# Shorter layer tail: the last tile pair's sums split over two PSUM banks, with the VectorE end-of-layer steps gathered into the last pair's step

A Trainium2 kernel in raw Bass, reviewed for correctness before it was run.

## The reference

~~~python
import numpy as np
import jax
import jax.numpy as jnp
def _softmax(x, axis=-1):
    return jax.nn.softmax(x, axis=axis)
def _gelu(x):
    return jax.nn.gelu(x, approximate=True)
def _silu(x):
    return jax.nn.silu(x)
def _sigmoid(x):
    return jax.nn.sigmoid(x)
def _layernorm(x, axis=-1, eps=1e-05):
    m = jnp.mean(x, axis=axis, keepdims=True)
    v = jnp.var(x, axis=axis, keepdims=True)
    return (x - m) / jnp.sqrt(v + eps)
def _scatter_add(tgt, idx, src, axis=0):
    return tgt.at[idx].add(src)
def _segment_sum(src, seg, n):
    return jax.ops.segment_sum(src, seg, n)
kernel_name = 'mk_gnn_resnorm_d1_gnn_r16_c835c6'
def setup_inputs(seed: int=0):
    np.random.seed(seed)
    _w = jnp.asarray
    def _rec_inputs():
        import jax
        import jax.numpy as jnp
        _gk = jax.random.key(seed)
        x = -0.0006008 + 1.001 * jax.random.normal(jax.random.fold_in(_gk, 1), (6250, 256), jnp.float32)
        src = jax.random.randint(jax.random.fold_in(_gk, 2), (100000,), 0, 6250, jnp.int32)
        dst = jnp.minimum((6250 * jax.random.uniform(jax.random.fold_in(_gk, 3), (100000,)) ** 2.0).astype(jnp.int32), 99999)
        _o = jnp.argsort(dst, stable=True)
        src = src[_o]
        dst = dst[_o]
        edge_attr_32 = 0.000398968 + 1.00027 * jax.random.normal(jax.random.fold_in(_gk, 11), (100000, 32), jnp.float32)
        edge_type_3 = jax.random.randint(jax.random.fold_in(_gk, 13), (100000,), 0, 3, jnp.int32)
        return (x, src, dst, edge_attr_32, edge_type_3)
    x, src, dst, edge_attr_32, edge_type_3 = _rec_inputs()
    def _L0_gnn_setup():
        import jax, jax.numpy as jnp
        import numpy as np
        N_NODES = 625
        N_EDGES = 10000
        D = 256
        NUM_REL = 3
        NUM_DISTS = 32
        N_LAYERS = 3
        def _gcn_forward(x, edge_index, edge_type, edge_attr, weights, roots, biases, edge_w, edge_b):
            n = x.shape[0]
            src, dst = (edge_index[0], edge_index[1])
            ew = edge_attr @ edge_w + edge_b
            rel_masks = [(edge_type == i).astype(x.dtype) for i in range(NUM_REL)]
            inv_cnt = [1.0 / jnp.maximum(jax.ops.segment_sum(m, dst, num_segments=n), 1.0) for m in rel_masks]
            for l in range(N_LAYERS):
                residual = x
                msg = jax.nn.relu(x[src] * ew)
                out = jnp.zeros((n, D), dtype=x.dtype)
                for i in range(NUM_REL):
                    h = jax.ops.segment_sum(msg * rel_masks[i][:, None], dst, num_segments=n)
                    h = h * inv_cnt[i][:, None]
                    out = out + h @ weights[l, i]
                out = out + x @ roots[l] + biases[l]
                x = residual + jax.nn.relu(out)
            return x
        key = jax.random.key(seed)
        ks = jax.random.split(key, 12)
        s = 1.0 / np.sqrt(D)
        inp = {'x': jax.random.normal(ks[0], (N_NODES, D), dtype=jnp.float32), 'edge_index': jax.random.randint(ks[1], (2, N_EDGES), 0, N_NODES, dtype=jnp.int32), 'edge_type': jax.random.randint(ks[2], (N_EDGES,), 0, NUM_REL, dtype=jnp.int32), 'edge_attr': jax.random.normal(ks[3], (N_EDGES, NUM_DISTS), dtype=jnp.float32), 'weights': jax.random.normal(ks[4], (N_LAYERS, NUM_REL, D, D), dtype=jnp.float32) * s, 'roots': jax.random.normal(ks[5], (N_LAYERS, D, D), dtype=jnp.float32) * s, 'biases': jax.random.normal(ks[6], (N_LAYERS, D), dtype=jnp.float32) * 0.01, 'edge_w': jax.random.normal(ks[7], (NUM_DISTS, D), dtype=jnp.float32) * (1.0 / np.sqrt(NUM_DISTS)), 'edge_b': jax.random.normal(ks[8], (D,), dtype=jnp.float32) * 0.01}
        return inp
    _L0_gnn_all = _L0_gnn_setup()
    _L0_gnn_in = {k: v for k, v in _L0_gnn_all.items() if k in ('weights', 'roots', 'biases', 'edge_w', 'edge_b')}
    del _L0_gnn_all
    return {'x': x, 'src': src, 'dst': dst, 'edge_attr_32': edge_attr_32, 'edge_type_3': edge_type_3, 'L0_gnn_weights': _L0_gnn_in['weights'], 'L0_gnn_roots': _L0_gnn_in['roots'], 'L0_gnn_biases': _L0_gnn_in['biases'], 'L0_gnn_edge_w': _L0_gnn_in['edge_w'], 'L0_gnn_edge_b': _L0_gnn_in['edge_b']}
def reference(x, src, dst, edge_attr_32, edge_type_3, L0_gnn_weights, L0_gnn_roots, L0_gnn_biases, L0_gnn_edge_w, L0_gnn_edge_b):
    import jax
    import jax.numpy as jnp
    def _L0_gnn_ref(x, edge_index, edge_type, edge_attr, weights, roots, biases, edge_w, edge_b):
        import jax, jax.numpy as jnp
        import numpy as np
        N_NODES = 625
        N_EDGES = 10000
        D = 256
        NUM_REL = 3
        NUM_DISTS = 32
        N_LAYERS = 3
        def _gcn_forward(x, edge_index, edge_type, edge_attr, weights, roots, biases, edge_w, edge_b):
            n = x.shape[0]
            src, dst = (edge_index[0], edge_index[1])
            ew = edge_attr @ edge_w + edge_b
            rel_masks = [(edge_type == i).astype(x.dtype) for i in range(NUM_REL)]
            inv_cnt = [1.0 / jnp.maximum(jax.ops.segment_sum(m, dst, num_segments=n), 1.0) for m in rel_masks]
            for l in range(N_LAYERS):
                residual = x
                msg = jax.nn.relu(x[src] * ew)
                out = jnp.zeros((n, D), dtype=x.dtype)
                for i in range(NUM_REL):
                    h = jax.ops.segment_sum(msg * rel_masks[i][:, None], dst, num_segments=n)
                    h = h * inv_cnt[i][:, None]
                    out = out + h @ weights[l, i]
                out = out + x @ roots[l] + biases[l]
                x = residual + jax.nn.relu(out)
            return x
        return _gcn_forward(x, edge_index, edge_type, edge_attr, weights, roots, biases, edge_w, edge_b)
    edge_index = jnp.stack([src, dst])
    x = _layernorm(x + _L0_gnn_ref(x, edge_index, edge_type_3, edge_attr_32, L0_gnn_weights, L0_gnn_roots, L0_gnn_biases, L0_gnn_edge_w, L0_gnn_edge_b), axis=-1)
    return x
_drawn_inputs = setup_inputs
def setup_inputs(seed=0):
    import zlib
    import numpy as np
    out = dict(_drawn_inputs(seed))
    spreads = {}
    factors = {'L0_gnn_biases': 8.0, 'L0_gnn_edge_b': 8.0}
    for name, (base, spread) in spreads.items():
        noise = np.random.default_rng([zlib.crc32(name.encode()), seed]).standard_normal(out[name].shape)
        drawn = base * np.exp(spread * noise) if base else spread * noise
        out[name] = jnp.asarray(drawn.astype(out[name].dtype))
    for name, factor in factors.items():
        out[name] = (out[name] * factor).astype(out[name].dtype)
    return out
~~~

## The kernel before

This version passed the check below.

Parts that the change does not touch are left out, as marked.

~~~python
import concourse.bass as bass
from concourse import mybir
from contextlib import ExitStack
def head_tile(g):
    return 4 * g + 2 if g < 195 else 0
def quad(j):
    return (j - 2) // 4 if j >= 2 else 195
def plan():
    rest = [g for g in range(195) if not 7 <= g < 22]
    order = [rest[i // 2] if i % 2 == 0 else rest[-1 - i // 2] for i in range(len(rest))]
    order += list(range(7, 22)) + [195]
    place = [4 * order.index(quad(j)) + j - head_tile(quad(j)) for j in range(782)]
    def tile(node, way):
        u = min(1.0, max(0.0, node / 6250.0)) ** 0.5
        return min(782.0, max(0.0, 781.25 * u + way * 6 * (100000 * u * (1 - u)) ** 0.5 / 128))
    spans = [(int(tile(128 * k - 32, -1)) if k else 0, min(782, int(tile(128 * (k + 1), 1)) + 1)) for k in range(49)]
    ready = sorted((max(place[a:b]) // 2 + 3, k) for k, (a, b) in enumerate(spans))
    starts, last = [], -4
    for i, (q, k) in enumerate(ready):
        q = max(q, last + 6)
        q += q % 2 if q < 390 else 0
        starts.append(q)
        last = q
    first = []
    for g in range(196):
# ... lines 26 to 45 left out
def gnn_program(nc, x_in, src, dst, edge_attr, edge_type, weights, roots, biases, edge_w, edge_b,
                src_t, dst_t, typ_t, head, head7, head4, due, out):
    F32, F32R, BF16, I32 = mybir.dt.float32, mybir.dt.float32r, mybir.dt.bfloat16, mybir.dt.int32
    ALU = mybir.AluOpType
    ACT = mybir.ActivationFunctionType
    AX = mybir.AxisListType
    DVE = mybir.EngineType.DVE
    N, E, D, R, L = 6250, 100000, 256, 3, 3
    NT = 782
    LAST = E - 128 * (NT - 1)
    NP = NT // 2
    CH = 7
    CL = NT - 128 * (CH - 1)
    WN = 32
    WK = WN * R
    ACC = N * R + WK
    NB = 49
    NLAST = N - 128 * (NB - 1)
    NG = NQ = 196
    XR, SR, TR, AR = 12, 8, 3, 6
    XB, XT, TB = 4, 2, 4
    PAD = 1000000
    BR = 196
    HW = 12
    HIGH = -4096
    x1 = nc.dram_tensor("x1", (N, D), F32).ap()
    x2 = nc.dram_tensor("x2", (N, D), F32).ap()
    attr_t = nc.dram_tensor("attr_t", (NG, 64, 512), F32).ap()
    HR = 128 * R * NB
    sums = nc.dram_tensor("sums", (HR + 128, D), F32).ap()
# ... lines 76 to 85 left out
    with ctx:
        def sb(name, shape, dt=F32):
            return ctx.enter_context(nc.sbuf_tensor(name, shape, dt))
        def sem(name):
            return ctx.enter_context(nc.semaphore(name))
# ... lines 91 to 99 left out
        S = sb("S", [128, SR, WK])
        at = sb("at", [128, TR, 512], F32R)
        hs = sb("hs", [128, 3, 4, 64])
        W = sb("W", [128, 8, D])
# ... lines 104 to 136 left out
        HZ = (128 * R * NB + 128) // 2 * D // 128
# ... lines 138 to 141 left out
        for i, k in enumerate(later):
            clear_step[max(1 + i, 2 * reach[k] - 12)] = k
        assert early == [0, 1, 2, 3] + list(range(early[4], NB)) and len(clear_step) == len(later)
        assert all(P0 >= 384 * 4 and P0 + 4 * NT + 2 * D <= 384 * early[4] for k in early)
        assert [clear_step[q] for q in sorted(clear_step)] == later
        assert all(q < 2 * reach[k] for q, k in clear_step.items())
# ... lines 148 to 151 left out
        bank = [ctx.enter_context(nc.psum_tensor(f"bank{i}", [128, 512], F32)) for i in range(8)]
        pE = bank[0:2]
        pA = bank[2:4]
        pT = bank[4]
        pH = bank[5]
# ... lines 157 to 160 left out
        s_hd, s_br = sem("s_hd"), sem("s_br")
        s_pf, s_pt, s_pc, s_wsb = (sem(n) for n in ("s_pf", "s_pt", "s_pc", "s_wsb"))
        s_ch = sem("s_ch")
        s_z0 = sem("s_z0")
        s_flag = sem("s_flag")
        s_g = sems("s_g", XR)
        s_e, s_m, s_r, s_S, s_sc, s_acc = (sem(n) for n in ("s_e", "s_m", "s_r", "s_S", "s_sc", "s_acc"))
        s_an = sems("s_an", 3)
        s_hi, s_lo, s_tr, s_atc = sem("s_hi"), sem("s_lo"), sem("s_tr"), sem("s_atc")
        s_ao = sems("s_ao", TR)
        s_at = sems("s_at", TR)
        s_oh, s_ob, s_cn, s_cm, s_inv, s_df = (sem(n) for n in (
            "s_oh", "s_ob", "s_cn", "s_cm", "s_inv", "s_df"))
        s_w = sem("s_w")
        s_xl = sems("s_xl", XB)
        s_x0 = sems("s_x0", 2)
        s_xt, s_xc, s_d0, s_d1, s_f0, s_f1, s_nm, s_z = (sem(n) for n in (
            "s_xt", "s_xc", "s_d0", "s_d1", "s_f0", "s_f1", "s_nm", "s_z"))
        s_rd, s_ax = sem("s_rd"), sem("s_ax")
        s_dc = sems("s_dc", TB)
        s_st, s_sq, s_no = sem("s_st"), sem("s_sq"), sem("s_no")
        s_dm, s_d2, s_hz = sem("s_dm"), sem("s_d2"), sem("s_hz")
        s_xo = sems("s_xo", TB)
        producers = {"load": ("sync", 16), "swdge0": ("gpsimd", 16), "swdge1": ("gpsimd", 16),
                     "swdge2": ("gpsimd", 16), "pool": ("gpsimd", 1), "act": ("scalar", 1),
                     "pe": ("tensor", 1), "dve": ("vector", 1)}
        s_gen = {p: sem(f"s_gen_{p}") for p in producers}
        s_turn = {p: sem(f"s_turn_{p}") for p in ("sync", "gpsimd", "scalar", "tensor", "vector")}
        block = ctx.enter_context(nc.Block())
        def uses(l, i, depth, per):
            return len(range(i, l * per, depth))
        def tile(n):
            return head_tile(order[n // 4]) + n % 4
        short = order.index(quad(NT - 1))
        def attrs(g):
            return 16 * (g // 3 + 1) + (16 if g % 3 == short % 3 and g >= short else 0)
        def starting(q, lag):
            return [k for k in range(NB) if starts[k] + lag == q]
        def wide(l, k):
            return l == 0 and k < NB - 4 and starts[k + 1] - starts[k] >= 6
        def turn_step(k):
            return starts[k] - (2 if k < NB - 1 else 7)
        def mix_step(l, k, m):
            if m == 0 and k == NB - 1:
                return NP - 2
            return starts[k] + (2 * m if wide(l, k) else 1 + m)
        def products(k, m):
            b = pD[m // 2] if k < NB - 1 else (pT, pT, pE[0], pE[1])[m]
            return b[0:rows(k), 256 * (m % 2):256 * (m % 2) + 256]
        def acc_by(k):
            return min(NT, 2 * (starts[k] - 2))
        def slot(l, j):
            return 4 * ((l * NQ + j // 4) % (SR // 4)) + j % 4
        end = starts[-1] + 16
        G_x, G_sum = xg[:, 0, :], xg[:, 3, :]
        G_w, G_at = xg[0:33, 1, :], xg[0:33, 2, 0:128]
        G_eq, G_eqb, G_tri = xg[:, 4, 0:128], xg[:, 4, 128:256], xg[:, 5, 0:128]
        G_h = xg[:, 6:9, :]
        G_key, G_lo, G_hb, G_bef, G_ok, G_row, G_dump = (xg[:, 9, c:c + 1] for c in range(7))
        G_inv = xg[:, 9, 8:11]
        G_src, G_dst, G_node, G_hi, G_typ = (xg[:, 9, c:c + 1].bitcast(I32) for c in range(12, 17))
        G_one = xg[:, 5, 128:256].bitcast(BF16)[:, 0:147]
        G_an = hs[:, 0, 0, 0:32]
        G_T = t[:, 0:4, :].rearrange("p a (b c) -> p (a b) c", c=128)
        G_t, G_x0, G_xb = xT[:, 0, :], xT[:, 1, :], xblk[:, 0, :]
        G_pk, G_pc = bank[0][:, 256:384], pH[:, 0:147]
        def start_steps():
            return [
                ("load", lambda e, i: e.dma_start(G_w[0:32, :], edge_w)),
                ("load", lambda e, i: e.dma_start(G_w[32:33, :], edge_b.rearrange("(a n) -> a n", a=1))),
                ("dve", lambda e, i: e.memset(G_at[32:33, :], 1.0)),
                ("dve", lambda e, i: e.memset(G_an, 0.0)),
                ("dve", lambda e, i: e.memset(inv[:, :], 0.0)),
                ("pool", lambda e, i: e.memset(accf[:, 0:HZ], 0.0)),
                ("pool", lambda e, i: e.memset(G_tri, 1.0)),
                ("pool", lambda e, i: e.affine_select(out=G_tri, in_=G_tri, compare_op=ALU.is_gt, fill=0.0, base=0,
                                                      pattern=[[-1, 128]], channel_multiplier=1)),
                ("pool", lambda e, i: e.iota(G_dump, [[0, 1]], base=HR, channel_multiplier=1,
                                             allow_small_or_imprecise_dtypes=True)),
            ]
        def layer_steps(l):
            half = (HR + 128) // 2
            zero = [("load", lambda e, i, h=h: e.dma_start(
                sums[half * h:half * (h + 1), :].rearrange("(p r) d -> p (r d)", p=128),
                accf[:, 0:HZ])) for h in range(2)]
            return zero + [("load", lambda e, i, r=r: e.dma_start(
                W[:, 2 * r:2 * r + 2, :],
                (weights[l, r] if r < R else roots[l]).rearrange("(h p) o -> p h o", p=128))) for r in range(R + 1)] + [
                ("load", lambda e, i: e.dma_start(bias[:, :], biases[l:l + 1, :].broadcast_to([128, D])))]
        def col(a, i):
            return a[:, i:i + 1] if isinstance(i, int) else a[:, bass.ds(i, 1)]
        def edge_steps(l, n):
            steps = [
                ("load", lambda e, i: e.dma_start(G_an[0:n, :], edge_attr[bass.ds(i * 128, n), :])),
# ... lines 255 to 282 left out
                ("dve", lambda e, i: e.tensor_copy(G_dst, G_row)),
                ("pe", lambda e, i: e.matmul(pA[0][:, 0:256], G_eq, G_x, start=True, stop=True)),
                ("act", lambda e, i: e.activation(G_sum, pA[0][:, 0:256], ACT.Copy)),
                (f"swdge{l}", lambda e, i: e.indirect_dma_start(
                    out=sums, out_offset=bass.IndirectOffsetOnAxis(ap=G_dst, axis=0), in_=G_sum, in_offset=None,
# ... lines 288 to 351 left out
        def general(eng, name):
            done = dict.fromkeys(producers, 0)
            last = [None]
            def phase(steps, i0=0, times=1):
                per = {p: producers[p][1] * sum(s[0] == p for s in steps) for p in producers}
# ... lines 357 to 366 left out
                mine = any(producers[p][0] == name for p, _ in steps)
                if producers[steps[0][0]][0] == name and last[0]:
                    eng.wait_ge(s_gen[last[0]], done[last[0]])
                if mine and times == 1:
                    issue(i0, 0)
                elif mine:
                    with eng.Fori(i0, i0 + times) as i:
                        issue(i, i - i0)
                for p in producers:
                    done[p] += times * per[p]
                last[0] = steps[-1][0]
            if name == "sync":
                eng.wait_ge(s_z0, 2)
# ... lines 380 to 410 left out
        def _(eng):
# ... lines 412 to 436 left out
            def reload_attr(l, g):
                G = l * NG + g
                eng.wait_ge(s_e, l * NP + 2 * max(0, g - TR + 1))
                w = 128 * tiles_of(g)
                eng.dma_start(at[0:64, G % TR, 0:w].bitcast(F32), attr_t[g, :, 0:w]).then_inc(s_at[G % TR], 16)
# ... lines 442 to 460 left out
            def fast():
                for l in range(L):
                    late = (13, 9, 15)[l]
                    for q in range(-4, end):
                        if l == 0 and q % 2 == 0:
                            if 3 <= q // 2 + 4 < NG:
                                load_attr(q // 2 + 4)
                            if 0 <= q // 2 < NG:
                                keep_attr(q // 2)
                        if l and q % 2 == 0 and q // 2 + 2 < NG:
                            reload_attr(l, q // 2 + 2)
                        if q == 0:
# ... lines 473 to 478 left out
                            if l == L - 1:
                                load_x0(0)
                                load_x0(1)
                        if q == 8 and l:
                            load_weights(l)
                        for k in starting(q, 8 if l else 12):
                            if k + XB < NB:
                                load_x(l, k + XB)
                        for k in starting(q, 9):
                            if l == L - 1 and k + 2 < NB:
                                load_x0(k + 2)
                        for k in starting(q, late):
# ... lines 491 to 498 left out
        def _(eng):
# ... lines 500 to 516 left out
            def gather(l, j):
                n = l * NT + j
                if n >= XR:
                    eng.wait_ge(s_sc, 2 * ((n - XR) // 2 + 1))
                eng.indirect_dma_start(
                    out=xg[:, n % XR, :], out_offset=None, in_=xs[l],
# ... lines 523 to 535 left out
        def _(eng):
# ... lines 537 to 570 left out
            def fast():
                for l in range(L):
                    for q in range(-6, end):
                        Q = l * NP + q
                        if 0 <= q < NP:
                            eng.wait_ge(s_m, Q + 1)
                            v = xg[:, (2 * Q) % XR:(2 * Q) % XR + 2, :]
                            eng.activation(v, v, ACT.Relu).then_inc(s_r, 1)
                        if l == 0 and q % 2 == 0 and 1 <= (q + 2) // 2 < NG:
                            attr_copy((q + 2) // 2)
                        for k in [k for k in range(NB) if q == turn_step(k) + 1]:
# ... lines 582 to 585 left out
                            eng.activation(xT[:, K % XT, :].rearrange("p (h n) -> p h n", h=2)[:, :, 0:n],
                                           pT[:, 0:256].rearrange("p (h n) -> p h n", h=2)[:, :, 0:n],
                                           ACT.Copy).then_inc(s_xc, 1)
                        if l == 0 and q % 2 == 0 and 1 <= (q + 6) // 2 < NG:
                            high((q + 6) // 2)
                        if l == 0 and 0 <= q + 1 < NP:
                            for j in (2 * q + 2, 2 * q + 3):
                                if j == 0:
                                    eng.wait_ge(s_pc, 2)
                                if j >= AR:
                                    eng.wait_ge(s_sc, j - AR + 1)
                                eng.activation(oh_a[:, j % AR, :], iota[:, 1:129], ACT.Sign,
                                               bias=lo[:, tile(j):tile(j) + 1]).then_inc(s_oh, 1)
                        if l == 0 and q in clear_step:
                            clear(*columns(clear_step[q]))
                        if l < L - 1:
# ... lines 602 to 609 left out
                            for k in starting(q, 14):
                                norm(k)
            both(eng, "scalar", fast)
        @block.tensor
        def _(eng):
            eng.wait_ge(s_id, 2)
            eng.wait_ge(s_pf, 1)
            eng.wait_ge(s_cst, 2)
            eng.matmul(bank[1][0:1, 510:511], bad[:, 0:1], ones[:, :], start=True, stop=False)
            eng.matmul(bank[1][0:1, 510:511], bad[:, 1:2], ones[:, :], start=False, stop=True).then_inc(s_pt, 1)
            turned = [0]
            def attr_turn(g):
                eng.wait_ge(s_lo, g + 1)
                eng.wait_ge(s_atc, g)
                eng.wait_ge(s_xc, turned[0])
                for i in range(tiles_of(g)):
                    last = eng.transpose(pT[0:64, 128 * i:128 * i + 128], hs[:, g % 3, i, :], ident[:, :])
                last.then_inc(s_tr, 1)
            attr_turn(0)
            eng.wait_ge(s_wsb, 2)
            eng.wait_ge(s_one, 1)
            def edge_weights(l, q):
                Q = l * NP + q
                g = q // 2
                sl, times = ring(l, g, TR, NG)
                if q % 2 == 0:
                    if l == 0:
                        eng.wait_ge(s_atc, g + 1)
                    else:
                        eng.wait_ge(s_at[sl], 16 * (times - uses(1, sl, TR, NG)))
                if Q >= 2:
                    eng.wait_ge(s_m, Q - 1)
                if l and q == 0:
                    eng.wait_ge(s_f0, NB * l)
                    eng.wait_ge(s_f1, NB * l)
                for i in range(2):
                    c = 256 * (q % 2) + 128 * i
                    for p in range(2):
                        last = eng.matmul(pE[Q % 2][:, 256 * i:256 * i + 256], at[:, sl, c:c + 128],
                                          wsb[:, p, :], start=(p == 0), stop=(p == 1))
                last.then_inc(s_e, 1)
            def collect(l, q):
                V = l * NP + q
                eng.wait_ge(s_r, V + 1)
                if V >= 2:
                    eng.wait_ge(s_acc, 2 * (V - 1))
                eng.wait_ge(s_S, q // 2 + 1 + l * NQ)
                if l == 0:
                    eng.wait_ge(s_ob, q // 2 + 1)
                    eng.wait_ge(s_oh, 2 * V + 2)
                    for i in range(2):
                        eng.matmul(pA[V % 2][:, 384:384 + HW], oh_a[:, (2 * V + i) % AR, :],
                                   oh_b[:, slot(l, 2 * q + i), :], start=(i == 0), stop=(i == 1))
                for i in range(2):
                    n = 2 * V + i
                    for h in range(2):
                        last = eng.matmul(pA[V % 2][:, 192 * i + 96 * h:192 * i + 96 * h + 96],
                                          xg[:, n % XR, 128 * h:128 * h + 128], S[:, slot(l, 2 * q + i), :],
                                          start=True, stop=True)
                    last.then_inc(s_sc, 1)
            def count(k):
                V = starts[k]
                eng.wait_ge(s_acc, min(NT - 2, 2 * (V - 1)))
                if k == 0:
                    eng.wait_ge(s_df, 4)
                else:
                    eng.wait_ge(s_inv, 2 * k - 1)
                eng.wait_ge(s_cn, min(NP, starts[k] - 1))
                eng.matmul(pA[V % 2][:, 400:403], diff[:, :], cnt[:, 3 * blocks[k]:3 * blocks[k] + 3],
                           start=True, stop=True).then_inc(s_cm, 1)
            def turn_x(l, k):
                K, n = NB * l + k, rows(k)
                eng.wait_ge(s_xl[K % XB], 16 * (K // XB + 1))
                if K:
                    eng.wait_ge(s_xc, K)
                if l == 0:
                    eng.wait_ge(s_atc, min(NG, turn_step(k) // 2 + 2))
                    turned[0] += 1
                for h in range(2):
                    last = eng.transpose(pT[:, 128 * h:128 * h + n], xblk[0:n, K % XB, 128 * h:128 * h + 128],
                                         ident[0:n, 0:n])
                last.then_inc(s_xt, 1)
            def mix(l, k, m):
                K, n = NB * l + k, rows(k)
                o = products(k, m)
                if k == NB - 1 and m == 0:
                    eng.wait_ge(s_atc, NG)
                if k == NB - 1 and m == 2:
                    eng.wait_ge(s_m, (l + 1) * NP)
                if m == 0:
                    eng.wait_ge(s_xc, K + 1)
                if m == 0 and 0 < k < NB - 1:
                    eng.wait_ge(s_f0, K)
                if m == 0:
                    if k == 0:
                        eng.wait_ge(s_w, 80 * (l + 1))
                if m == 1:
                    eng.wait_ge(s_acc, l * NT + acc_by(k))
                if m == 2 and 0 < k < NB - 1:
                    eng.wait_ge(s_f1, K)
                for h in range(2):
                    r = m - 1
                    a = (acc[:, h, 384 * blocks[k] + r:384 * blocks[k] + r + 3 * (n - 1) + 1:3] if m
                         else xT[:, K % XT, 128 * h:128 * h + n])
                    last = eng.matmul(o, a, W[:, 2 * (r % 4) + h, :], start=(h == 0), stop=(h == 1))
                if m % 2:
                    last.then_inc(pair_done[m // 2], 1)
                elif k == NB - 1:
                    last.then_inc(s_d2 if m else s_dm, 1)
            pair_done = [s_d0, s_d1]
            def fast():
                for l in range(L):
                    for q in range(-3, end):
                        if 0 <= q + 1 < NP:
                            edge_weights(l, q + 1)
                        if l == 0:
                            for k in starting(q, 1):
                                count(k)
                        if 0 <= q - 1 < NP:
                            collect(l, q - 1)
                        for k in range(NB):
                            for m in range(R + 1):
                                if q == mix_step(l, k, m):
                                    mix(l, k, m)
                        if l == 0 and q % 2 and 1 <= (q + 3) // 2 < NG:
                            attr_turn((q + 3) // 2)
                        for k in range(NB):
# ... lines 737 to 740 left out
        def _(eng):
# ... lines 742 to 760 left out
            link(eng.tensor_tensor(duet[:, 0, :], base[:, :], duet[:, 0, :], ALU.is_lt))
            link(eng.tensor_tensor(duet[:, 1, :], base[:, :], duet[:, 1, :], ALU.is_gt))
            link(eng.tensor_reduce(bad[:, 1:2], duet[:, :, :].rearrange("p a c -> p (a c)"), AX.X, ALU.add))
            eng.sem_inc(s_pf, 1)
            eng.wait_ge(s_typ, 16)
            eng.scalar_tensor_tensor(kr[:, :], p_off, 3.0, p_typ, ALU.mult, ALU.add).then_inc(s_pc, 1)
            split(0)
            eng.wait_ge(s_ew, 48)
            eng.wait_ge(s_cst, 4)
            link(eng.tensor_tensor(p_high.bitcast(I32), p_ew.bitcast(I32), mask[:, :].to_broadcast([128, D]),
                                   ALU.bitwise_and))
            eng.tensor_copy(wsb[:, 0, :], p_high).then_inc(s_wsb, 1)
            eng.tensor_tensor(wsb[:, 1, :], p_ew, p_high, ALU.subtract).then_inc(s_wsb, 1)
            eng.wait_ge(s_br, 16)
            eng.tensor_scalar(brow[:, :], brow[:, :], 3.0, None, ALU.mult).then_inc(s_flag, 1)
            eng.wait_ge(s_pt, 1)
            eng.tensor_copy(flag[:, :], bank[1][0:1, 510:511]).then_inc(s_flag, 1)
            link(eng.tensor_scalar(lo[:, :].bitcast(I32), p_dst, 127, None, ALU.bitwise_and))
            eng.tensor_scalar(lo[:, :], lo[:, :].bitcast(I32), -1.0, 0.5, ALU.mult, ALU.add).then_inc(s_pc, 1)
            link(eng.tensor_copy(steps_of, iota[:, :]))
            link(eng.tensor_scalar(p_dst, p_dst, 7, None, ALU.logical_shift_right))
            eng.scalar_tensor_tensor(hb[:, :], p_dst, 3.0, p_typ, ALU.mult, ALU.add).then_inc(s_pc, 1)
            eng.wait_ge(s_pc, 3)
            eng.wait_ge(s_wsb, 2)
            def selectors(l, q):
                j, w = 2 * q, min(4, NT - 2 * q)
                c = tile(j)
                at4 = slot(l, j)
                if l or j >= SR:
                    eng.wait_ge(s_sc, l * NT + (j - 4 if j >= SR else 0 if j else -2))
                eng.tensor_tensor(S[:, at4:at4 + w, :], steps_of[:, 1:WK + 1].unsqueeze(1).to_broadcast([128, w, WK]),
                                  kr[:, c:c + w].unsqueeze(2).to_broadcast([128, w, WK]),
                                  ALU.is_equal).then_inc(s_S, 1)
                if l == 0:
                    f = 3 * first[quad(c)]
                    eng.tensor_tensor(oh_b[:, at4:at4 + w, :],
                                      steps_of[:, 1 + f:1 + f + HW].unsqueeze(1).to_broadcast([128, w, HW]),
                                      hb[:, c:c + w].unsqueeze(2).to_broadcast([128, w, HW]),
                                      ALU.is_equal).then_inc(s_ob, 1)
            def add_sums(l, q, i):
                V = l * NP + q
                n = 2 * V + i
                if l == 0 and i == 0 and (q == 0 or cleared(q) > cleared(q - 1)):
                    eng.wait_ge(s_z0, cleared(q))
                eng.wait_ge(s_sc, 2 * V + 2)
                if n:
                    eng.wait_ge(s_acc, n)
                a = acc[:, :, bass.ds(bases.pop(2 * q + i), WK)]
                eng.tensor_tensor(a, a, pA[V % 2][:, 192 * i:192 * i + 192]
                                  .rearrange("p (h w) -> p h w", h=2), ALU.add).then_inc(s_acc, 1)
            def block_ops(l, k):
                K, n = NB * l + k, rows(k)
                i = K % TB
                tt = t[0:n, i, :]
                def wait_own():
                    eng.wait_ge(s_dc[i], steps[i])
                def op(ins):
                    steps[i] += 1
                    ins.then_inc(s_dc[i], 1)
                def mean(r):
                    m = r + 1
                    return eng.scalar_tensor_tensor(tt, products(k, m),
                                                    inv[0:n, 3 * blocks[k] + r:3 * blocks[k] + r + 1],
                                                    tt, ALU.mult, ALU.add)
                def first():
                    if k < NB - 1:
                        eng.wait_ge(s_d0, K + 1)
                    else:
                        eng.wait_ge(s_dm, l + 1)
                    eng.wait_ge(s_xo[i], 16 * (K // TB))
                    op(eng.tensor_tensor(tt, products(k, 0), bias[0:n, :], ALU.add))
                def mean0():
                    wait_own()
                    if k == NB - 1:
                        eng.wait_ge(s_d0, K + 1)
                    eng.wait_ge(s_inv, 2 * min(K + 1, NB))
                    mean(0).then_inc(s_f0, 1)
                def mean1():
                    eng.wait_ge(s_f0, K + 1)
                    if k < NB - 1:
                        eng.wait_ge(s_d1, K + 1)
                    else:
                        eng.wait_ge(s_d2, l + 1)
                    op(mean(1))
                def mean2():
                    wait_own()
                    if k == NB - 1:
                        eng.wait_ge(s_d1, K + 1)
                    mean(2).then_inc(s_f1, 1)
                def residual():
                    eng.wait_ge(s_f1, K + 1)
                    if l == L - 1 and k == NB - 1:
                        eng.wait_ge(s_ax, k + 1)
                    eng.scalar_tensor_tensor(tt, tt, 0.0, xblk[0:n, K % XB, :], ALU.max, ALU.add).then_inc(s_rd, 1)
# ... lines 855 to 880 left out
                    op(eng.reciprocal(rs[0:n, k % 2, :], sd[0:n, k % 2, :]))
                def shift():
                    wait_own()
                    eng.wait_ge(s_st, k + 1)
                    eng.scalar_tensor_tensor(nm[0:n, k % 2, :], mv[0:n, k % 2, 0:1], -1.0, rs[0:n, k % 2, :],
                                             ALU.mult, ALU.mult).then_inc(s_nm, 1)
                ops = [first, mean0, mean1, mean2, residual]
                if k == NB - 1 and l < L - 1:
                    return [first], [mean0, mean1, mean2, residual]
                if k == NB - 1:
                    return [join, first], [mean0, mean1, mean2, residual, stats, aggr, recip, shift]
                if wide(l, k):
                    return [o for f in ops for o in (f, pause)]
                return ops if l < L - 1 else ops + [add_x, stats, aggr, pause, recip, shift]
            def add_counts(q):
                f = 3 * first[quad(tile(2 * q))]
                if q == NP - 1:
                    eng.wait_ge(s_sc, NT)
                eng.wait_ge(s_cn, q)
                eng.wait_ge(s_cm, sum(p - 1 <= q for p in starts))
                eng.tensor_tensor(cnt[:, f:f + HW], cnt[:, f:f + HW], pA[q % 2][:, 384:384 + HW],
                                  ALU.add).then_inc(s_cn, 1)
            def count_ops(k, i):
                v = inv[:, 3 * blocks[k]:3 * blocks[k] + 3]
                if i == 0:
                    eng.wait_ge(s_cm, k + 1)
                    eng.tensor_scalar(v, pA[starts[k] % 2][:, 400:403], 1.0, None, ALU.max).then_inc(s_inv, 1)
                else:
                    eng.wait_ge(s_inv, 2 * k + 1)
                    eng.reciprocal(v, v).then_inc(s_inv, 1)
            steps = [0] * TB
            bases = {}
            def fast():
                for l in range(L):
                    todo = {}
                    for q in range(-6, end):
                        Q = l * NP + q
                        if 0 <= q < NP and q % 2 == 0:
                            w, c = min(4, NT - 2 * q), tile(2 * q)
                            row, c = 32 * ((c + 2) // BR), (c + 2) % BR
                            _, vals = nc.values_load_multi_w_load_instructions(
                                brow[row:row + 1, c:c + w], engines=[DVE], min_val=0, max_val=R * (N - 1),
                                skip_runtime_bounds_check_because="three times a node's number")
                            bases.update({2 * q + i: v for i, v in enumerate(vals)})
                        if 0 <= q < NP:
                            for i in range(2):
                                n = 2 * Q + i
                                eng.wait_ge(s_g[n % XR], 16 * (n // XR + 1))
                            eng.wait_ge(s_e, Q + 1)
                            v = xg[:, (2 * Q) % XR:(2 * Q) % XR + 2, :]
                            eng.tensor_tensor(v, v, pE[Q % 2][:, :].rearrange("p (i d) -> p i d", i=2),
                                              ALU.mult).then_inc(s_m, 1)
                        if q == 2 and l:
                            eng.wait_ge(s_z, NB * l)
                        if q == NP:
                            assert not todo
                            early_ops, final_ops = block_ops(l, NB - 1)
                            for f in early_ops:
                                f()
                        if q == NP + 1 and l == 0:
                            add_counts(q - 2)
                        if 0 <= q - 2 < NP:
                            add_sums(l, q - 2, 0)
                        if 0 <= q < NP and q % 2 == 0:
                            selectors(l, q)
                        if l == 0 and q % 2 and 1 <= (q + 6) // 2 < NG:
                            split((q + 6) // 2)
                        for k in list(todo):
                            todo[k].pop(0)()
                            if not todo[k]:
                                del todo[k]
                        for k in range(NB):
                            if q == starts[k] + 2 and k < NB - 1:
                                todo[k] = block_ops(l, k)
                        if l == 0:
                            for i, lag in ((0, 2), (1, 3)):
                                for k in starting(q, lag):
                                    if k < NB - 1:
                                        count_ops(k, i)
                            if 0 <= q - 2 < NP - 1:
                                add_counts(q - 2)
                        if 0 <= q - 2 < NP:
                            add_sums(l, q - 2, 1)
                        if q == NP + 1:
                            if l == 0:
                                count_ops(NB - 1, 0)
                                count_ops(NB - 1, 1)
                            for f in final_ops:
                                f()
            both(eng, "vector", fast)
_INS = ["x", "src", "dst", "edge_attr_32", "edge_type_3", "L0_gnn_weights", "L0_gnn_roots", "L0_gnn_biases",
        "L0_gnn_edge_w", "L0_gnn_edge_b"]
def kernel(**inputs):
    import numpy as _np
    import concourse.bacc as _bacc
    from concourse import mybir as _mybir
    from concourse.bass_utils import run_bass_kernel_spmd as _run
    nc = _bacc.Bacc("TRN2", target_bir_lowering=False, num_devices=1)
    arrays, args = {}, []
    for name in _INS:
        a = _np.ascontiguousarray(inputs[name])
        arrays[f"in_{name}_dram"] = a
        args.append(nc.dram_tensor(f"in_{name}_dram", a.shape, _mybir.dt.from_np(a.dtype), kind="ExternalInput").ap())
    def given(name, a):
        a = _np.ascontiguousarray(a)
        arrays[f"in_{name}_dram"] = a
        args.append(nc.dram_tensor(f"in_{name}_dram", a.shape, _mybir.dt.from_np(a.dtype), kind="ExternalInput").ap())
    def turned(a, pad):
        a = _np.ascontiguousarray(a)
        full = _np.full((128 * 782,), pad, a.dtype)
        full[0:a.size] = a
        return full.reshape(782, 128).T
    head = _np.zeros((1, 896), _np.int32)
    head[0, 0:782] = _np.ascontiguousarray(inputs["dst"])[0::128]
    given("src_t", turned(inputs["src"], 0))
    given("dst_t", turned(inputs["dst"], 1000000))
    given("typ_t", turned(inputs["edge_type_3"], 0))
    given("head", head)
    given("head7", head.reshape(7, 128).T)
    given("head4", _np.repeat(_np.concatenate([head[0, 894:896], head[0, 0:782]]).reshape(4, 196), 32, axis=0))
    given("due", block_limits())
    out = nc.dram_tensor("out_0_dram", (6250, 256), _mybir.dt.float32, kind="ExternalOutput").ap()
    gnn_program(nc, *args, out)
    r = _run(nc, [arrays], core_ids=[0])
    return r.results[0]["out_0_dram"]
~~~

## The change

The change shortens the end of each layer. The last pair's two tile sums go to the two banks of `pA` through `sums_bank`, so each half can be added into `acc` as soon as its own matmuls finish. VectorE drains pair 388 before the last edge multiply and then runs the remaining sums, counts and last-block steps back to back in step `NP - 1`. TensorE gets `s_acc` waits that free the second bank before the last tile and before the next layer's first pair.

~~~diff
--- before.py
+++ after.py
@@ -201,13 +201,16 @@
         def turn_step(k):
             return starts[k] - (2 if k < NB - 1 else 7)
         def mix_step(l, k, m):
             if m == 0 and k == NB - 1:
-                return NP - 2
+                return NP - 1
             return starts[k] + (2 * m if wide(l, k) else 1 + m)
         def products(k, m):
             b = pD[m // 2] if k < NB - 1 else (pT, pT, pE[0], pE[1])[m]
             return b[0:rows(k), 256 * (m % 2):256 * (m % 2) + 256]
+        def sums_bank(l, q, i):
+            V = l * NP + q
+            return pA[(V + (i if q == NP - 1 else 0)) % 2]
         def acc_by(k):
             return min(NT, 2 * (starts[k] - 2))
         def slot(l, j):
             return 4 * ((l * NQ + j // 4) % (SR // 4)) + j % 4
@@ -650,9 +653,11 @@
                 last.then_inc(s_e, 1)
             def collect(l, q):
                 V = l * NP + q
                 eng.wait_ge(s_r, V + 1)
-                if V >= 2:
+                if l and q == 0:
+                    eng.wait_ge(s_acc, 2 * V)
+                elif V >= 2:
                     eng.wait_ge(s_acc, 2 * (V - 1))
                 eng.wait_ge(s_S, q // 2 + 1 + l * NQ)
                 if l == 0:
                     eng.wait_ge(s_ob, q // 2 + 1)
@@ -661,10 +666,12 @@
                         eng.matmul(pA[V % 2][:, 384:384 + HW], oh_a[:, (2 * V + i) % AR, :],
                                    oh_b[:, slot(l, 2 * q + i), :], start=(i == 0), stop=(i == 1))
                 for i in range(2):
                     n = 2 * V + i
+                    if q == NP - 1 and i == 1:
+                        eng.wait_ge(s_acc, 2 * V)
                     for h in range(2):
-                        last = eng.matmul(pA[V % 2][:, 192 * i + 96 * h:192 * i + 96 * h + 96],
+                        last = eng.matmul(sums_bank(l, q, i)[:, 192 * i + 96 * h:192 * i + 96 * h + 96],
                                           xg[:, n % XR, 128 * h:128 * h + 128], S[:, slot(l, 2 * q + i), :],
                                           start=True, stop=True)
                     last.then_inc(s_sc, 1)
             def count(k):
@@ -801,13 +808,13 @@
                 V = l * NP + q
                 n = 2 * V + i
                 if l == 0 and i == 0 and (q == 0 or cleared(q) > cleared(q - 1)):
                     eng.wait_ge(s_z0, cleared(q))
-                eng.wait_ge(s_sc, 2 * V + 2)
+                eng.wait_ge(s_sc, 2 * V + (1 + i if q == NP - 1 else 2))
                 if n:
                     eng.wait_ge(s_acc, n)
                 a = acc[:, :, bass.ds(bases.pop(2 * q + i), WK)]
-                eng.tensor_tensor(a, a, pA[V % 2][:, 192 * i:192 * i + 192]
+                eng.tensor_tensor(a, a, sums_bank(l, q, i)[:, 192 * i:192 * i + 192]
                                   .rearrange("p (h w) -> p h w", h=2), ALU.add).then_inc(s_acc, 1)
             def block_ops(l, k):
                 K, n = NB * l + k, rows(k)
                 i = K % TB
@@ -921,8 +928,12 @@
                             _, vals = nc.values_load_multi_w_load_instructions(
                                 brow[row:row + 1, c:c + w], engines=[DVE], min_val=0, max_val=R * (N - 1),
                                 skip_runtime_bounds_check_because="three times a node's number")
                             bases.update({2 * q + i: v for i, v in enumerate(vals)})
+                        if q == NP - 1:
+                            selectors(l, q)
+                            add_sums(l, q - 2, 0)
+                            add_sums(l, q - 2, 1)
                         if 0 <= q < NP:
                             for i in range(2):
                                 n = 2 * Q + i
                                 eng.wait_ge(s_g[n % XR], 16 * (n // XR + 1))
@@ -931,15 +942,29 @@
                             eng.tensor_tensor(v, v, pE[Q % 2][:, :].rearrange("p (i d) -> p i d", i=2),
                                               ALU.mult).then_inc(s_m, 1)
                         if q == 2 and l:
                             eng.wait_ge(s_z, NB * l)
-                        if q == NP:
+                        if q == NP - 1:
                             assert not todo
                             early_ops, final_ops = block_ops(l, NB - 1)
+                            if l == 0:
+                                add_counts(q - 2)
+                            add_sums(l, q - 1, 0)
+                            add_sums(l, q - 1, 1)
+                            if l == 0:
+                                add_counts(q - 1)
                             for f in early_ops:
                                 f()
-                        if q == NP + 1 and l == 0:
-                            add_counts(q - 2)
+                            if l == 0:
+                                add_counts(q)
+                            add_sums(l, q, 0)
+                            add_sums(l, q, 1)
+                            if l == 0:
+                                count_ops(NB - 1, 0)
+                                count_ops(NB - 1, 1)
+                            for f in final_ops:
+                                f()
+                            break
                         if 0 <= q - 2 < NP:
                             add_sums(l, q - 2, 0)
                         if 0 <= q < NP and q % 2 == 0:
                             selectors(l, q)
@@ -960,14 +985,8 @@
                             if 0 <= q - 2 < NP - 1:
                                 add_counts(q - 2)
                         if 0 <= q - 2 < NP:
                             add_sums(l, q - 2, 1)
-                        if q == NP + 1:
-                            if l == 0:
-                                count_ops(NB - 1, 0)
-                                count_ops(NB - 1, 1)
-                            for f in final_ops:
-                                f()
             both(eng, "vector", fast)
 _INS = ["x", "src", "dst", "edge_attr_32", "edge_type_3", "L0_gnn_weights", "L0_gnn_roots", "L0_gnn_biases",
         "L0_gnn_edge_w", "L0_gnn_edge_b"]
 def kernel(**inputs):
~~~

## The check

The check is the build for the chip, then a run in the instruction-level simulator with its race detector on. The run must end, and the outputs must be finite and agree with the reference within bounds. The ways it can end:

A. it passes
B. a data race: two accesses to the same memory (SBUF, PSUM or DRAM) that nothing orders, a PSUM bank conflict among them
C. a semaphore race: a wait that different increments can meet, or an increment or clear that is not ordered with a wait and can change what the wait sees
D. deadlock or hang: instructions wait on each other for ever, whether the build finds the cycle, the simulator stops, or the run times out
E. NaN or inf turns up in an output or on the way
F. wrong values: finite, but they differ from the reference by more than the check allows
G. a read of memory that was never written or still holds another tile's data, or an access out of bounds
H. the build refuses the kernel: no space, an operand or instruction that the hardware rules do not allow, or a check of the builder such as low-precision accumulation
I. the chip stops the program with an error

## The review, before the run

Numbers used: NT = 782, NP = 391, last pair q = 390 (tiles 780 and 781). Block 0 needs tiles 0 and 1, which `plan` places last, so it is ready at 781//2 + 3 = 393. The three blocks before it become ready at about 362 and start near 362, 368 and 374. Hence `starts[48]` = 393.

**PSUM `pA`, count columns 384:396, layer 0.** TensorE writes them in `collect`: `pA[V % 2][:, 384:384 + HW]`. VectorE reads them in `add_counts`. `collect` never waits on `s_cn`. Its only bank guard is `eng.wait_ge(s_acc, 2 * (V - 1))`.

In the old order that guard covered the counts too, because `add_counts(q - 2)` ran before `add_sums(l, q - 2, 1)`. The new tail runs `selectors(390)`, `add_sums(388, 0)`, `add_sums(388, 1)`, the multiply of pair 390, and only then `add_counts(388)`.

`collect(0, 390)` needs:
- `s_r` ≥ 391, from the ReLU, which needs only the multiply;
- `s_acc` ≥ 778, given by `add_sums(388, 1)`;
- `s_S` and `s_ob` ≥ 196, given by `selectors(390)`;
- `s_oh` ≥ 782, from ScalarE.

All VectorE signals in that list come before `add_counts(388)`. The count matmul then overwrites `pA[0][:, 384:396]`, exactly the bytes `add_counts(388)` reads. The new `wait_ge(s_acc, 2 * V)` comes after that matmul and only for i = 1. `mix(48, 0)`, which lies between, waits on `s_xc` and `s_atc` only. Nothing orders the read before the write. In practice the ReLU is long enough that the value is probably right, but only timing protects it.

**Same bank, pair 389.** The i = 1 matmuls of `collect(390)` write `pA[1]` after `s_acc` ≥ 780. `add_counts(389)` reads `pA[1][:, 384:396]` after `add_sums(389, 1)` has already given 780. Columns are disjoint, but the bank is shared. The Trainium skill's PSUM page says two engines in one bank and quadrant collide even at disjoint columns.

**`count(48)`.** V = 393, so it writes `pA[1][:, 400:403]`. It waits for `s_acc` ≥ 780, `s_inv` ≥ 95 and `s_cn` ≥ 391. `add_counts(390)` raises `s_cn` to 391 before `add_sums(390, 1)`, which now reads `pA[1]`. The cap `min(NT - 2, ...)` suited the old layout, in which pair 390 lay wholly in `pA[0]`. This is another unordered pair in one bank.

**Checked and found safe.**
- Progress: `mix(48, 0)` at TensorE step 390 precedes `collect(390)`, so `first` gets `s_dm`. The wait for 780 is met by `add_sums(389, 1)`, which needs only `collect(389)`. `add_counts(390)` waits for `s_sc` = 782, which then arrives. `count(48)` and the remaining mixes follow. No cycle found.
- `assert not todo`: block 47 starts near 374 and has at most 11 operations, popped at 377 to 387, before step 390.
- `s_sc` for the last pair: waits of 2V + 1 and 2V + 2 match one increment per tile.
- Next layer: `s_acc` ≥ 2V at q = 0 is 782·l, so both banks' sums are drained.
- `S` ring: `selectors(390)` waits for `s_sc` ≥ 776, which frees the slots of tiles 772 to 775.
- `pT`: `first` runs before `add_sums(390, 1)`, and `mix(48, 1)` waits for `s_acc` = 782 within the layer.
- The `break` drops no VectorE work: sums and counts of 388 to 390, `count_ops` and the final operations are all issued.
- Numerics: the additions into `acc` and `cnt` keep their order, and shapes and dtypes are unchanged.

The least trusted place is `add_counts(q - 2)` after the last multiply, against the count matmul of `collect(0, 390)`.

Chances: A 7%, B 86%, C 2%, D 2%, E 0.5%, F 1%, G 0.5%, H 0.5%, I 0.5%.

Forecast: B

## The result

The version failed with a data race.

~~~text
PsumBankConflict: PSUM bank conflict (core 0): PE WRITE(bank2) and the earlier DVE READ(bank2) both use PSUM bank 2, partitions 0-31, and nothing orders them: the earlier instruction is DVE instruction #2503 and engine PE is only synchronized with DVE instructions through #2502. Two engines may not access one 2048-byte PSUM bank within the same 32-partition quadrant at the same time, reads included and whether or not their bytes overlap (here partitions 0-127 on DVE and 0-127 on PE): the bank is one single-ported RAM per partition and the hardware does not arbitrate. On trn2 the NEFF runs to completion and NRT reports TRAINIUM_NC_ERROR_TYPE_PSUM_COLLISION (NRT_EXEC_COMPLETED_WITH_ERR, code 1004), a colliding read can return corrupted data and a colliding Activation or DVE write is mostly dropped; measured for every pairing of a PE write, an Activation read or write and a DVE read or write in one block, clean across quadrants and across banks. Order the two with a semaphore wait, or put them on different banks. (neuron-cc's scheduler fences such pairs, in a pass concourse does not run; Tile serializes the accesses to each PSUM bank.)
Prior Instruction I-50978 : DVE TensorTensor wait:S[s_cm]>=48 out=[dt.float32@cnt_set:[[148, 128], [1, 12]]] in=[dt.float32@cnt_set:[[148, 128], [1, 12]], dt.float32@bank2_set+384:[[512, 128], [1, 12]]] op=AluOpType.add  update:S[s_cn]++1
Current Instruction I-27426 :  PE Matmult wait:S[s_oh]>=782 out=[dt.float32@bank2_set+384:[[512, 128], [1, 12]]] in=[dt.bfloat16@oh_b_set+48:[[96, 128], [1, 12]], dt.bfloat16@oh_a_set:[[768, 128], [1, 128]]] start_tensor_calc=True stop_tensor_calc=False tile_size=(128, 128) tile_position=(0, 0) 
~~~

## The repair

A later version passed the same check. Against the failing version:

~~~diff
--- before.py
+++ after.py
@@ -670,19 +670,19 @@
                     if q == NP - 1 and i == 1:
                         eng.wait_ge(s_acc, 2 * V)
                     for h in range(2):
                         last = eng.matmul(sums_bank(l, q, i)[:, 192 * i + 96 * h:192 * i + 96 * h + 96],
                                           xg[:, n % XR, 128 * h:128 * h + 128], S[:, slot(l, 2 * q + i), :],
                                           start=True, stop=True)
                     last.then_inc(s_sc, 1)
             def count(k):
                 V = starts[k]
-                eng.wait_ge(s_acc, min(NT - 2, 2 * (V - 1)))
+                eng.wait_ge(s_acc, 2 * (V - 1) if k < NB - 1 else NT)
                 if k == 0:
                     eng.wait_ge(s_df, 4)
                 else:
                     eng.wait_ge(s_inv, 2 * k - 1)
                 eng.wait_ge(s_cn, min(NP, starts[k] - 1))
                 eng.matmul(pA[V % 2][:, 400:403], diff[:, :], cnt[:, 3 * blocks[k]:3 * blocks[k] + 3],
                            start=True, stop=True).then_inc(s_cm, 1)
             def turn_x(l, k):
                 K, n = NB * l + k, rows(k)
@@ -926,38 +926,38 @@
                             w, c = min(4, NT - 2 * q), tile(2 * q)
                             row, c = 32 * ((c + 2) // BR), (c + 2) % BR
                             _, vals = nc.values_load_multi_w_load_instructions(
                                 brow[row:row + 1, c:c + w], engines=[DVE], min_val=0, max_val=R * (N - 1),
                                 skip_runtime_bounds_check_because="three times a node's number")
                             bases.update({2 * q + i: v for i, v in enumerate(vals)})
                         if q == NP - 1:
                             selectors(l, q)
                             add_sums(l, q - 2, 0)
+                            if l == 0:
+                                add_counts(q - 2)
                             add_sums(l, q - 2, 1)
                         if 0 <= q < NP:
                             for i in range(2):
                                 n = 2 * Q + i
                                 eng.wait_ge(s_g[n % XR], 16 * (n // XR + 1))
                             eng.wait_ge(s_e, Q + 1)
                             v = xg[:, (2 * Q) % XR:(2 * Q) % XR + 2, :]
                             eng.tensor_tensor(v, v, pE[Q % 2][:, :].rearrange("p (i d) -> p i d", i=2),
                                               ALU.mult).then_inc(s_m, 1)
                         if q == 2 and l:
                             eng.wait_ge(s_z, NB * l)
                         if q == NP - 1:
                             assert not todo
                             early_ops, final_ops = block_ops(l, NB - 1)
-                            if l == 0:
-                                add_counts(q - 2)
                             add_sums(l, q - 1, 0)
-                            add_sums(l, q - 1, 1)
                             if l == 0:
                                 add_counts(q - 1)
+                            add_sums(l, q - 1, 1)
                             for f in early_ops:
                                 f()
                             if l == 0:
                                 add_counts(q)
                             add_sums(l, q, 0)
                             add_sums(l, q, 1)
                             if l == 0:
                                 count_ops(NB - 1, 0)
                                 count_ops(NB - 1, 1)
~~~

## Which parts matter

Each of these was run through the same check:

- only the part of the repair at lines 679 to 679 (from `eng.wait_ge(s_acc, min(NT - 2, 2 * (V - 1)))`) of the failing version: failed with a data race, as before
- only the part of the repair at lines 935 to 935 (from `add_sums(l, q - 2, 1)`) of the failing version: failed with a data race ("RaceCondition: Single-core race (core 0) / READ(cnt) without proper synchronization with prior op WRITE(cnt) which is DVE instruction #2501, but this READ is only synchronized with DVE instructions through #2500. / Prior Instruction I-50967 : DVE TensorTensor wait:S[s_cm]>=48 out=[dt.float32@cnt_set:[[148, 128], [1, 12]]] in=[dt.float32@cnt_set:[[148, 128], [1, 12]], dt.float32@bank2_set+384:[[512, 128], [1, 12]]] op=AluOpType.add  update:S[s_cn]++1")
- only the part of the repair at lines 949 to 955 (from `if l == 0:`) of the failing version: deadlocked ("DeadlockException: Deadlock detected! / simulate(): machine quiescent with 25 timeline(s) still parked — deadlock: /   core 0 I-1047: parked on SemWait { wait: SyncWait { sync_type: semaphore, id: 171, ant_name: Some("s_rd"), wait_mode: sem_ge_imm, wait_value: Some(49), wait_reg: None }, receive_overhead_ns: 0 }")
- the repair without its part at lines 679 to 679 (from `eng.wait_ge(s_acc, min(NT - 2, 2 * (V - 1)))`) of the failing version: failed with a data race ("PsumBankConflict: PSUM bank conflict (core 0): DVE READ(bank3) and the earlier PE WRITE(bank3) both use PSUM bank 3, partitions 0-31, and nothing orders them: the earlier instruction is PE instruction #5227 and engine DVE is only synchronized with PE instructions through #5226. Two engines may not access one 2048-byte PSUM bank within the same 32-partition quadrant at the same time, reads included and whether or not their bytes overlap (here partitions 0-127 on PE and 0-127 on DVE): the bank is one single-ported RAM per partition and the hardware does no")
- the repair without its part at lines 935 to 935 (from `add_sums(l, q - 2, 1)`) of the failing version: deadlocked ("DeadlockException: Deadlock detected! / simulate(): machine quiescent with 25 timeline(s) still parked — deadlock: /   core 0 I-1047: parked on SemWait { wait: SyncWait { sync_type: semaphore, id: 171, ant_name: Some("s_rd"), wait_mode: sem_ge_imm, wait_value: Some(49), wait_reg: None }, receive_overhead_ns: 0 }")
- the repair without its part at lines 949 to 955 (from `if l == 0:`) of the failing version: failed with a data race ("RaceCondition: Single-core race (core 0) / READ(cnt) without proper synchronization with prior op WRITE(cnt) which is DVE instruction #2501, but this READ is only synchronized with DVE instructions through #2500. / Prior Instruction I-50967 : DVE TensorTensor wait:S[s_cm]>=48 out=[dt.float32@cnt_set:[[148, 128], [1, 12]]] in=[dt.float32@cnt_set:[[148, 128], [1, 12]], dt.float32@bank2_set+384:[[512, 128], [1, 12]]] op=AluOpType.add  update:S[s_cn]++1")

## Why

**The fault.** In step `q == NP - 1` (390) the change issues VectorE work in this order: `selectors(l, q)`, `add_sums(l, q - 2, 0)`, `add_sums(l, q - 2, 1)`, the multiply of pair 390, then `add_counts(q - 2)`. That last call reads `pA[0][:, 384:396]`, because 388 is even, and `pA[0]` is bank 2.

On TensorE, `collect(0, 390)` starts with the count matmul `eng.matmul(pA[V % 2][:, 384:384 + HW], ...)` into the same bytes. Its waits are:
- `s_r` ≥ 391: the ReLU, which follows the multiply;
- `s_acc` ≥ 2·(390 − 1) = 778: `add_sums(388, 1)`;
- `s_S` and `s_ob` ≥ 196: `selectors(390)`;
- `s_oh` ≥ 782: ScalarE.

Every VectorE signal among these comes before `add_counts(388)`. No wait on `s_cn` stands in `collect`.

Counting in code order, the two `add_sums` are #2500 and #2501, the multiply is #2502 and `add_counts(388)` is #2503. These are the message's numbers: PE is synchronized through #2502, and the unordered read is #2503. The old loop issued `add_counts(q - 2)` before `add_sums(l, q - 2, 1)`, so the `s_acc` wait covered the count read as well.

**What removes it.** The insertion at line 935 puts `add_counts(388)` back before `add_sums(388, 1)`. The edit at 949 to 955 deletes the late call. The increment to 778 then follows the read in the in-order queue. This is a real ordering, not a silenced check.

The two edits are halves of one move:
- With the insertion but not the deletion, `add_counts(388)` runs twice. The second call's wait on `s_cn` asks for no more than 388, which calls 0 to 387 already gave, so its read of `cnt` is not ordered after #2501, which in these runs is the first call. Both such runs report that race.
- With the deletion but not the insertion, no `add_counts(388)` exists and `s_cn` stops at 388. `add_counts(389)` waits on VectorE for 389 for ever. It stands before `final_ops`, whose `residual` would bring `s_rd` to 49, the value the printed waiter is parked on. Both such runs deadlock.

**The second race.** Line 679 is needed too. Without it the rest of the repair fails on bank 3.

`starts[48]` is 781//2 + 3 = 393, so `count(48)` writes `pA[1][:, 400:403]`. Its old waits are met once `s_acc` is 780 and `add_counts(390)` has raised `s_cn` to 391. `add_sums(390, 1)` comes later and now reads `pA[1]` through `sums_bank`. It waits for `s_sc` ≥ 782, the last sums matmul. That fits #5226, with `count(48)` as #5227.

The cap `min(NT - 2, ...)` was sound while pair 390 lay wholly in `pA[0]`. Waiting for `NT` puts `count(48)` after that read. Line 679 has nothing to do with the first message, and alone it leaves that failure as before.

**Not settled.** The edit at 949 to 955 also swaps `add_counts(389)` with `add_sums(389, 1)`. By the code, the failing version's order lets `wait_ge(s_acc, 2 * V)` (780) release the writes of tile 781 into `pA[1]` while `add_counts(389)` may still read that bank. The swap was not run on its own, so no run shows that it is needed. The reader in the `cnt` races, the two instructions of the bank 3 conflict and the VectorE wait in the deadlocks are not printed; they are read from the code.

## On a chip

It can do harm on a chip: the Trainium skill's PSUM page reports that a TensorE write and a VectorE read overlapping in one bank and quadrant raise a collision error and can return wrong data. Here both also touch the same count columns, so by the code a late read would take pair 390's counts for pair 388's. Whether the two ever overlap depends on timing that nothing shown measures; in the simulated run the read came first.

## The review in hindsight

The review forecast B, and the place it trusted least is the pair in the message. The deciding step was to list every wait of `collect(0, 390)` and ask which VectorE instruction meets each one: "All VectorE signals in that list come before `add_counts(388)`." It also saw why the old order was safe: "In the old order that guard covered the counts too".

Its third suspicion, `count(48)` against `add_sums(390, 1)` under the cap `min(NT - 2, ...)`, fits the bank 3 conflict that appears when the repair is run without line 679. Its second, pair 389 in `pA[1]`, matches the swap in the repair but was never run alone. No step needs correcting.

## What to carry to other kernels

When a change reorders an engine's instructions, list each semaphore wait elsewhere that relied on the old order: an increment says nothing of what its engine issues after it. Here one wait on `s_acc` had also been guarding a read that raises `s_cn`. When data moves to another PSUM bank, recheck every other reader and writer of that bank, even at disjoint columns, and every wait whose limit or cap was chosen for the old placement.
